# A change to a kernel

A Trainium2 kernel in Tile for eight cores. Each change is traced through the code before it is run; then its result is given, and at the end why.

## The inputs

From the reference program:

~~~python
kernel_name = 'mk_recurrent_d1_jaxref_r4_8a3611'
~~~

The reference program's inputs, by name, type and shape, before any split over the cores:

~~~text
L0_attn_x: bfloat16 [1, 4096, 256]
L0_attn_time_decay: bfloat16 [256]
L0_attn_time_first: bfloat16 [256]
L0_attn_time_mix_k: bfloat16 [1, 1, 256]
L0_attn_time_mix_v: bfloat16 [1, 1, 256]
L0_attn_time_mix_r: bfloat16 [1, 1, 256]
L0_attn_Wk: bfloat16 [256, 256]
L0_attn_Wv: bfloat16 [256, 256]
L0_attn_Wr: bfloat16 [256, 256]
L0_attn_Wo: bfloat16 [256, 256]
L0_ffn_cn_w1: bfloat16 [256, 256]
L0_ffn_cn_b1: bfloat16 [256]
L0_ffn_cn_w2: bfloat16 [256, 128]
L0_ffn_cn_b2: bfloat16 [128]
L0_ffn_cn_w3: bfloat16 [128, 64]
L0_ffn_cn_b3: bfloat16 [64]
L0_ffn_cn_w4: bfloat16 [64, 1]
L0_ffn_cn_b4: bfloat16 [1]
L0_ffn_gc_w1: bfloat16 [256, 128]
L0_ffn_gc_b1: bfloat16 [128]
L0_ffn_gc_w2: bfloat16 [128, 64]
L0_ffn_gc_b2: bfloat16 [64]
L0_ffn_gc_w3: bfloat16 [64, 1]
L0_ffn_gc_b3: bfloat16 [1]
L0_ffn_adaptive_range: bfloat16 [1]
~~~

## The kernel

This version passes the check below.

~~~python
import numpy as np
import ml_dtypes
from concourse import mybir
import concourse.bass as bass
from concourse.masks import make_identity
from concourse.libnrt import PhysicalAddress, get_dma_mask_from_physical, logical_to_physical_core_id
A = mybir.AluOpType
F = mybir.ActivationFunctionType
AX = mybir.AxisListType.X
f32 = mybir.dt.float32
bf = mybir.dt.bfloat16
LNEXP_SET = "natural_log_exp_and_others"
GELU_SET = "gelu_and_others"
EXP_SET = "exp_and_others"
def input_shard_spec():
    return {"L0_attn_x": (None, ("core_a", "core_b", "hbm"), None)}
def _rank_table():
    t = np.zeros((8, 128, 32), np.float32)
    for r in range(8):
        e = np.zeros((8, 2), np.float32)
        if r:
            e[r - 1] = 1.0
        t[r, :, 0:16] = e.reshape(-1)
        for j in range(8):
            t[r, :, 16 + j] = 512.0 * (r - 1 - j) if j < r else 0.0
            t[r, :, 24 + j] = 0.0 if j < r else 1e38
    return t
def _ramp_rows():
    n = 511 - np.arange(512)
    r = np.zeros((4, 512), np.float32)
    r[0::2] = 256 * (n // 256)
    r[1::2] = n % 256
    return r
def kernel(tc, ins, outs):
    nc = tc.nc
    with nc.allow_low_precision(reason="bf16 intermediates of a bf16 kernel"), tc.manual_schedule():
        _body(tc, nc, ins, outs[0])
def _body(tc, nc, ins, out):
    V, S, T, G, Y = nc.vector, nc.scalar, nc.tensor, nc.gpsimd, nc.sync
    I = {k.replace("L0_attn_", "").replace("L0_ffn_", ""): v[(slice(None),) * len(v.shape)] for k, v in ins.items()}
    RG = [list(range(8))]
    with tc.sbuf_pool(name="s", bufs=1) as P, \
            tc.psum_pool(name="pk", bufs=2) as PK, \
            tc.psum_pool(name="pr", bufs=1) as PR, \
            tc.psum_pool(name="ph", bufs=1) as PH, \
            tc.psum_pool(name="pm", bufs=3) as PM:
        def sb(name, shape, dt=bf):
            return P.tile(shape, dt, name=name)
        def mm(name, shape, dt=f32):
            return PM.tile(shape, dt, name=name, tag="mm")
        dump = PR.tile([128, 128], f32, name="dump", tag="tiny")
        def tiny(name, shape):
            return PR.tile(shape, f32, name=name, tag="tiny")
        def warm(n):
            for _ in range(n):
                T.matmul(dump[:, 0:128], lhsT=ident[:], rhs=ident[:], start=True, stop=True)
        xt = sb("xt", [128, 4, 256])
        xv = I["x"][0].rearrange("(n p) c -> p n c", p=128)
        Y.dma_start(out=xt[:, 0:2], in_=xv[:, 0:2])
        Y.dma_start(out=xt[:, 2:4], in_=xv[:, 2:4])
        W = {}
        def loadw(n):
            W[n] = sb("w_" + n, [128, 2, 256])
            Y.dma_start(out=W[n][:], in_=I[n].rearrange("(c p) d -> p c d", p=128))
        stA = sb("stA", [10, 128])
        stB = sb("stB", [6, 128])
        def loadrow(q, t_, row, n):
            a = I[n]
            a = a[0, 0] if len(a.shape) == 3 else a
            q.dma_start(out=t_[row:row + 2, :], in_=a.rearrange("(c p) -> c p", p=128))
        loadrow(Y, stA, 4, "time_mix_k")
        loadw("Wk")
        loadrow(Y, stA, 6, "time_mix_v")
        loadrow(Y, stA, 8, "time_mix_r")
        loadw("Wv")
        loadw("cn_w1")
        loadw("Wr")
        loadw("Wo")
        gw1 = sb("gw1", [128, 2, 128])
        Y.dma_start(out=gw1[:], in_=I["gc_w1"].rearrange("(c p) d -> p c d", p=128))
        w2 = sb("w2", [128, 2, 128])
        Y.dma_start(out=w2[:], in_=I["cn_w2"].rearrange("(c p) d -> p c d", p=128))
        w3 = sb("w3", [128, 64])
        Y.dma_start(out=w3[:], in_=I["cn_w3"])
        gw2 = sb("gw2", [128, 64])
        Y.dma_start(out=gw2[:], in_=I["gc_w2"])
        b1r = sb("b1r", [2, 128])
        Y.dma_start(out=b1r[:], in_=I["cn_b1"].rearrange("(c p) -> c p", p=128))
        brow = sb("brow", [1, 4])
        S.preload_act_table_set(LNEXP_SET)
        V.memset(stB[:], 0.0)
        eps = sb("eps", [128, 1], f32)
        V.memset(eps[:], 1e-5)
        ones = sb("ones", [128, 256])
        V.memset(ones[:], 1.0)
        sgn = sb("sgn", [128, 2], f32)
        V.memset(sgn[0:64, 0:1], -1.0)
        V.memset(sgn[64:128, 0:1], 1.0)
        V.memset(sgn[0:64, 1:2], 1.0)
        V.memset(sgn[64:128, 1:2], -1.0)
        ident = sb("ident", [128, 128])
        make_identity(nc, ident[:])
        warm(30)
        loadrow(G, stA, 0, "time_decay")
        loadrow(G, stA, 2, "time_first")
        pid = G.partition_id()
        tab = sb("tab", [128, 32], f32)
        tdram = nc.inline_tensor(_rank_table(), "rank_table")
        G.dma_start(out=tab[:], in_=tdram[bass.ds(pid, 1)].rearrange("o p k -> (o p) k"))
        rrow = sb("rrow", [4, 512])
        rdram = nc.inline_tensor(_ramp_rows().astype(ml_dtypes.bfloat16), "ramp_rows")
        G.dma_start(out=rrow[:], in_=rdram[:, :])
        ind = sb("ind", [2, 512])
        G.memset(ind[:], 1.0)
        G.affine_select(out=ind[:], in_=ind[:], compare_op=A.is_ge, fill=0.0, base=0, pattern=[[1, 512]], channel_multiplier=-256)
        G.affine_select(out=ind[:], in_=ind[:], compare_op=A.is_ge, fill=0.0, base=255, pattern=[[-1, 512]], channel_multiplier=256)
        st = sb("st", [128, 4, 6], f32)
        mv = sb("mv", [128, 4, 2], f32)
        lnv = sb("lnv", [128, 4], f32)
        rstd = sb("rstd", [128, 4], f32)
        xn = sb("xn", [128, 4, 256])
        xT = sb("xT", [128, 2, 514])
        zero = sb("zero", [128, 1], f32)
        V.memset(zero[:], 0.0)
        def stats(h):
            for i in (2 * h, 2 * h + 1):
                V.bn_stats(st[:, i], xt[:, i])
            for i in (2 * h, 2 * h + 1):
                V.bn_aggr(mv[:, i], st[:, i])
            hs = slice(2 * h, 2 * h + 2)
            S.activation(lnv[:, hs], mv[:, hs, 1], F.Ln, bias=eps[:])
            S.activation(rstd[:, hs], lnv[:, hs], F.Exp, scale=-0.5)
        def norm_tile(i):
            V.tensor_scalar(xn[:, i], xt[:, i], mv[:, i, 0:1], rstd[:, i:i + 1], A.subtract, A.mult)
            tp = mm(f"tp{i}", [128, 2, 128], bf)
            for c in range(2):
                T.transpose(tp[:, c], xn[:, i, c * 128:(c + 1) * 128], ident[:])
            return tp
        def evac(i, tp):
            V.tensor_copy(xT[:, :, 2 + i * 128:130 + i * 128], tp[:])
        WA, WB = {}, {}
        col = sb("col", [128, 10], f32)
        om = sb("om", [128, 6], f32)
        def wtrans(n, c):
            tp = mm(f"t{n}{c}", [128, 256], bf)
            for d in range(2):
                T.transpose(tp[:, d * 128:(d + 1) * 128], W[n][:, d, c * 128:(c + 1) * 128], ident[:])
            return tp
        def wevac(q, n, c, tp):
            if c == 0:
                WA[n] = sb("A" + n, [128, 2, 256])
                WB[n] = sb("B" + n, [128, 2, 256])
            S.activation(WA[n][:, c], tp[:], F.Copy, scale=col[:, 4 + 2 * q + c:5 + 2 * q + c])
            S.activation(WB[n][:, c], tp[:], F.Copy, scale=om[:, 2 * q + c:2 * q + c + 1])
        stats(0)
        stats(1)
        colp = mm("colp", [128, 10])
        T.matmul(colp[:], lhsT=stA[:], rhs=ident[0:10, 0:10], start=True, stop=True)
        wk0 = wtrans("Wk", 0)
        t0 = norm_tile(0)
        t1 = norm_tile(1)
        V.tensor_copy(col[:], colp[:])
        V.tensor_scalar(om[:], col[:, 4:10], -1.0, 1.0, A.mult, A.add)
        evac(0, t0)
        warm(3)
        t2 = norm_tile(2)
        evac(1, t1)
        ew0 = sb("ew0", [128, 2], f32)
        S.activation(ew0[:], col[:, 0:2], F.Exp)
        wevac(0, "Wk", 0, wk0)
        wk1 = wtrans("Wk", 1)
        warm(3)
        t3 = norm_tile(3)
        evac(2, t2)
        warm(3)
        wevac(0, "Wk", 1, wk1)
        evac(3, t3)
        mine1 = sb("mine1", [128, 2], f32)
        V.tensor_copy(mine1[:], xT[:, :, 513])
        ev1 = sb("ev1", [128, 8, 2], f32)
        wn0 = sb("wn0", [128, 2], f32)
        G.tensor_scalar(wn0[:], ew0[:], -1.0, None, A.mult)
        w4c = sb("w4c", [128, 2, 4])
        wb = wn0[:].unsqueeze(2).to_broadcast([128, 2, 2])
        G.tensor_copy(w4c[:, :, 0:2], wb)
        G.tensor_tensor(w4c[:, :, 2:4], wb, w4c[:, :, 0:2], A.subtract)
        w4p = mm("w4p", [4, 2, 128], bf)
        w4r = sb("w4r", [4, 2, 128])
        for c in range(2):
            T.transpose(w4p[:, c], w4c[:, c], ident[:])
        S.activation(w4r[:], w4p[:], F.Copy)
        with tc.collective(replica_groups=RG, shared_outs=[ev1[:]], sems=1) as cc:
            inc = cc.remote_dma_broadcast_einops(ev1[:], mine1[:], remote_sem=cc.sems[0], repeat="R p f -> S p R f")
            cc.wait_inc(cc.sems[0], inc, acquire=[ev1[:]])
        wn = sb("wn", [128, 2], f32)
        G.tensor_tensor(wn[:], w4c[:, :, 0], w4c[:, :, 2], A.add)
        for n, w, row in (("cn_b2", 128, 0), ("gc_b1", 128, 1), ("cn_b3", 64, 2), ("gc_b2", 64, 3)):
            G.dma_start(out=stB[row:row + 1, 0:w], in_=I[n].unsqueeze(0))
        for n, row in (("cn_w4", 4), ("gc_w3", 5)):
            G.dma_start(out=stB[row:row + 1, 0:64], in_=I[n].rearrange("p o -> o p"))
        for i, n in enumerate(("cn_b4", "gc_b3", "adaptive_range")):
            G.dma_start(out=brow[:, i:i + 1], in_=I[n].unsqueeze(0))
        k = [PK.tile([128, 512], f32, name=f"k{c}", tag="k") for c in range(2)]
        def proj(dst, n, c, ramp=False):
            cs_ = slice(c * 128, (c + 1) * 128)
            for i in range(2):
                T.matmul(dst, lhsT=WA[n][:, i, cs_], rhs=xT[:, i, 2:514], start=(i == 0), stop=False, skip_group_check=True)
            if ramp:
                T.matmul(dst, lhsT=w4r[:, c], rhs=rrow[:], start=False, stop=False, skip_group_check=True)
                for i in range(2):
                    T.matmul(dst[:, 1:512], lhsT=WB[n][:, i, cs_], rhs=xT[:, i, 2:513], start=False, stop=False, skip_group_check=True)
            else:
                for i in range(2):
                    T.matmul(dst, lhsT=WB[n][:, i, cs_], rhs=xT[:, i, 1:513], start=False, stop=(i == 1), skip_group_check=True)
        wv0 = wtrans("Wv", 0)
        proj(k[0][:], "Wk", 0, ramp=True)
        wv1 = wtrans("Wv", 1)
        wevac(1, "Wv", 0, wv0)
        proj(k[1][:], "Wk", 1, ramp=True)
        wevac(1, "Wv", 1, wv1)
        S.preload_act_table_set(EXP_SET)
        w1 = W["cn_w1"]
        w1t = sb("w1t", [128, 2, 256])
        V.tensor_scalar(w1t[:, 0], w1[:, 1], sgn[:, 0:1], None, A.mult)
        V.tensor_scalar(w1t[:, 1], w1[:, 0], sgn[:, 1:2], None, A.mult)
        X12 = sb("X12", [128, 4, 512])
        def x12(i, eng):
            xp = mm(f"x12{i}", [128, 512])
            for o, wm in ((0, w1), (256, w1t)):
                for c in range(2):
                    T.matmul(xp[:, o:o + 256], lhsT=xT[:, c, 2 + i * 128:130 + i * 128], rhs=wm[:, c], start=(c == 0), stop=(c == 1))
            if eng is S:
                S.activation(X12[:, i], xp[:], F.Copy)
            else:
                V.tensor_copy(X12[:, i], xp[:])
        pr1 = sb("pr1", [128, 8, 2], f32)
        V.tensor_tensor(pr1[:], ev1[:], tab[:, 0:16].rearrange("p (j f) -> p j f", j=8), A.mult)
        V.tensor_reduce(xT[:, :, 1], pr1[:].rearrange("p j f -> p f j"), AX, A.add)
        for c in range(2):
            for i in range(2):
                T.matmul(k[c][:, 0:1], lhsT=WB["Wk"][:, i, c * 128:(c + 1) * 128], rhs=xT[:, i, 1:2], start=False, stop=(i == 1), skip_group_check=True)
        M = sb("M", [128, 2, 513], f32)
        mine2 = sb("mine2", [128, 8], f32)
        we = sb("we", [128, 2, 512])
        v = sb("v", [128, 2, 512])
        junk = sb("junk", [128, 512])
        V.memset(M[:, :, 0], -1e38)
        for c in range(2):
            V.tensor_tensor_scan(M[:, c, 1:513], zero[:].to_broadcast([128, 512]), k[c][:], -1e38, A.add, A.max)
            V.tensor_scalar(mine2[:, 3 * c:3 * c + 1], M[:, c, 512:513], -1.0, None, A.mult)
        smp = tiny("smp", [128, 2])
        x12(0, S)
        x12(1, S)
        vps = []
        for c in range(2):
            vp = mm(f"v{c}", [128, 512])
            proj(vp[:], "Wv", c)
            vps.append(vp)
            S.activation(we[:, c], k[c][:], F.Exp, bias=mine2[:, 3 * c:3 * c + 1], accum_out=mine2[:, 3 * c + 2:3 * c + 3])
            S.activation(v[:, c], vp[:], F.Copy)
        for c in range(2):
            for i in range(4):
                T.matmul(smp[:, c:c + 1], lhsT=xn[:, i, c * 128:(c + 1) * 128], rhs=ones[:, 0:1], start=(i == 0), stop=(i == 3))
        V.tensor_copy(mine2[:, 6:8], smp[:])
        ew = sb("ew", [128, 2], f32)
        V.tensor_scalar(ew[:], wn[:], -1.0, None, A.mult)
        sgb = sb("sgb", [128, 2], f32)
        V.tensor_tensor(sgb[:], wn[:], col[:, 2:4], A.add)
        WD = sb("WD", [128, 2, 8], f32)
        for c in range(2):
            V.scalar_tensor_tensor(WD[:, c], tab[:, 16:24], ew[:, c:c + 1], tab[:, 24:32], A.mult, A.add)
        V.tensor_scalar(sgb[:], sgb[:], -0.5, None, A.mult)
        for c in range(2):
            V.tensor_tensor_reduce(junk[:], we[:, c], v[:, c], 1.0, 0.0, A.mult, A.add, accum_out=mine2[:, 3 * c + 1:3 * c + 2])
        ev2 = sb("ev2", [128, 8, 8], f32)
        with tc.collective(replica_groups=RG, shared_outs=[ev2[:]], sems=1) as cc:
            inc = cc.remote_dma_broadcast_einops(ev2[:], mine2[:], remote_sem=cc.sems[0], repeat="R p f -> S p R f")
            cc.wait_inc(cc.sems[0], inc, acquire=[ev2[:]])
        wr0 = wtrans("Wr", 0)
        wr1 = wtrans("Wr", 1)
        wevac(2, "Wr", 0, wr0)
        wevac(2, "Wr", 1, wr1)
        cbp = tiny("cbp", [128, 9])
        T.matmul(cbp[:, 0:6], lhsT=stB[:], rhs=ident[0:6, 0:6], start=True, stop=True)
        T.matmul(cbp[:, 6:9], lhsT=ones[0:1, 0:128], rhs=brow[0:1, 0:3], start=True, stop=True)
        x12(2, V)
        cb = sb("cb", [128, 4], f32)
        V.tensor_copy(cb[:], cbp[:, 0:4])
        w4b = sb("w4b", [128, 2])
        V.tensor_copy(w4b[:], cbp[:, 4:6])
        sc = sb("sc", [128, 4], f32)
        V.tensor_scalar(sc[:, 0:2], cbp[:, 6:8], 0.5, None, A.mult)
        V.tensor_scalar(sc[:, 2:3], cbp[:, 8:9], 0.3, None, A.mult)
        V.tensor_scalar(sc[:, 3:4], cbp[:, 8:9], 0.7, None, A.mult)
        arI = sb("arI", [128, 128])
        V.tensor_scalar(arI[:], ident[:], sc[:, 2:3], None, A.mult)
        h1 = [PH.tile([128, 2, 256], f32, name=f"h1{h}") for h in range(2)]
        def h1_init(h):
            T.matmul(h1[h][:].rearrange("p a b -> p (a b)"), lhsT=b1r[:], rhs=ind[:], start=True, stop=False, skip_group_check=True)
            for o in range(2):
                for c in range(2):
                    T.matmul(h1[h][:, o], lhsT=w1[:, c, o * 128:(o + 1) * 128], rhs=xT[:, c, 2 + h * 256:258 + h * 256], start=False, stop=False, skip_group_check=True)
        thr = sb("thr", [128, 2, 512])
        rps = []
        for c in range(2):
            rp = mm(f"r{c}", [128, 512])
            proj(rp[:], "Wr", c)
            rps.append(rp)
        S.activation(thr[:, 0], rps[0][:], F.Tanh, scale=0.5)
        e4 = ev2[:, :, 0:6].rearrange("p j (c s) -> p c s j", c=2)
        NL = sb("NL", [128, 2, 8], f32)
        V.tensor_tensor(NL[:], e4[:, :, 0], WD[:], A.add)
        nO = sb("nO", [128, 2], f32)
        V.tensor_reduce(nO[:], NL[:], AX, A.min)
        wt = sb("wt", [128, 2, 8], f32)
        V.tensor_tensor(wt[:], NL[:], nO[:].unsqueeze(2).to_broadcast([128, 2, 8]), A.subtract)
        Cc = sb("Cc", [128, 2], f32)
        V.scalar_tensor_tensor(Cc[:], ew[:], -512.0, nO[:], A.mult, A.subtract)
        S.activation(wt[:], wt[:], F.Exp, scale=-1.0)
        e = sb("e", [128, 2, 512], f32)
        ea = sb("ea", [128, 2, 512], f32)
        eb = sb("eb", [128, 2, 512], f32)
        A2 = sb("A2", [128, 2, 512], f32)
        B2 = sb("B2", [128, 2, 512])
        th = sb("th", [128, 2, 512], f32)
        sg = sb("sg", [128, 2, 512])
        sr = sb("sr", [128, 2, 512])
        S.activation(thr[:, 1], rps[1][:], F.Tanh, scale=0.5)
        h1_init(0)
        h1_init(1)
        WoT = sb("WoT", [128, 2, 256])
        tp = mm("tWo", [128, 2, 256], bf)
        for c in range(2):
            for d in range(2):
                T.transpose(tp[:, c, d * 128:(d + 1) * 128], W["Wo"][:, d, c * 128:(c + 1) * 128], ident[:])
        for c in range(2):
            V.scalar_tensor_tensor(e[:, c], M[:, c, 0:512], Cc[:, c:c + 1], k[c][:], A.max, A.subtract)
            V.tensor_scalar(ea[:, c], e[:, c], 0.0, None, A.min)
            V.tensor_scalar(eb[:, c], e[:, c], 0.0, None, A.max)
            S.activation(A2[:, c], ea[:, c], F.Exp)
            S.activation(B2[:, c], eb[:, c], F.Exp, scale=-1.0)
            if c == 0:
                PQ = sb("PQ", [128, 2, 2], f32)
                pq8 = sb("pq8", [128, 2, 2, 8], f32)
                for s_ in range(2):
                    V.tensor_tensor(pq8[:, :, s_], e4[:, :, 1 + s_], wt[:], A.mult)
                V.tensor_reduce(PQ[:], pq8[:], AX, A.add)
        S.preload_act_table_set(GELU_SET)
        pS = sb("pS", [128, 2, 513])
        qS = sb("qS", [128, 2, 513])
        gm = sb("gm", [128, 2])
        gms = sb("gms", [128, 2], f32)
        V.tensor_reduce(gms[:], ev2[:, :, 6:8].rearrange("p j f -> p f j"), AX, A.add)
        V.tensor_copy(pS[:, :, 0], PQ[:, :, 0])
        V.tensor_copy(qS[:, :, 0], PQ[:, :, 1])
        V.tensor_scalar(gm[:], gms[:], 1.0 / 4096, None, A.mult)
        bv = sb("bv", [128, 2, 512])
        def scan(dst, c, data, init):
            V.tensor_tensor_scan(dst[:, c, 1:513], A2[:, c], data[:, c], init, A.mult, A.add)
        tw = sb("tw", [128, 4, 256])
        cs = sb("cs", [128, 3, 4], f32)
        cd = sb("cd", [128, 4], f32)
        negc = sb("negc", [128, 4], f32)
        g1 = sb("g1", [128, 2, 2, 256])
        g2 = sb("g2", [128, 2, 256])
        g3 = sb("g3", [64, 2, 256])
        t4 = sb("t4", [128, 3, 4], f32)
        dg1 = sb("dg1", [128, 4, 128])
        dg2 = sb("dg2", [128, 2, 4, 128])
        uu = sb("uu", [128, 4, 4], f32)
        base = sb("base", [128, 1], f32)
        baseI = sb("baseI", [128, 128])
        num = sb("num", [128, 2, 512])
        den = sb("den", [128, 2, 512])
        qm = sb("qm", [128, 2, 512])
        gh1 = sb("gh1", [128, 1])
        gh2 = sb("gh2", [64, 1])
        thg = sb("thg", [128, 1], f32)
        def cyc_a(cy, h):
            if cy:
                for j in range(2):
                    t_ = 2 * h + j
                    for o in range(2):
                        osl = slice(o * 128, (o + 1) * 128)
                        x2s = slice(256 + o * 128, 256 + (o + 1) * 128)
                        dst = h1[h][:, o, j * 128:(j + 1) * 128]
                        if cy == 1:
                            T.matmul(dst, lhsT=X12[:, t_, x2s], rhs=dg1[:, t_], start=False, stop=False, skip_group_check=True)
                        else:
                            T.matmul(dst, lhsT=X12[:, t_, x2s], rhs=dg2[:, 1, t_], start=False, stop=False, skip_group_check=True)
                            T.matmul(dst, lhsT=X12[:, t_, osl], rhs=dg2[:, 0, t_], start=False, stop=True, skip_group_check=True)
            S.activation(g1[:, h], h1[h][:], F.Gelu)
        def cyc_b(cy, h):
            hp = mm(f"h2{cy}{h}", [128, 256])
            for c in range(2):
                T.matmul(hp[:], lhsT=w2[:, c], rhs=g1[:, h, c], start=(c == 0), stop=(c == 1))
            S.activation(g2[:, h], hp[:], F.Gelu, bias=cb[:, 0:1])
        def cyc_c(cy, h):
            hp = mm(f"h3{cy}{h}", [64, 256])
            T.matmul(hp[:], lhsT=w3[:], rhs=g2[:, h], start=True, stop=True)
            S.activation(g3[:, h], hp[:], F.Gelu, bias=cb[0:64, 2:3])
        def cyc_d(cy, h):
            h4p = mm(f"h4{cy}{h}", [128, 2])
            for j in range(2):
                T.matmul(h4p[:, j:j + 1], lhsT=g3[:, h, j * 128:(j + 1) * 128], rhs=w4b[0:64, 0:1], start=True, stop=True)
            hs = slice(2 * h, 2 * h + 2)
            S.activation(t4[:, cy, hs], h4p[:], F.Tanh, scale=0.5, bias=sc[:, 0:1])
        def cyc_e(cy, h):
            hs = slice(2 * h, 2 * h + 2)
            if cy == 0:
                for t_ in (2 * h, 2 * h + 1):
                    V.scalar_tensor_tensor(dg1[:, t_], arI[:], t4[:, 0, t_:t_ + 1], baseI[:], A.mult, A.add)
                G.tensor_scalar(cs[:, 0, hs], t4[:, 0, hs], sc[:, 2:3], base[:, 0:1], A.mult, A.add)
                G.tensor_scalar(negc[:, hs], cs[:, 0, hs], -1.0, None, A.mult)
            elif cy == 1:
                for t_ in (2 * h, 2 * h + 1):
                    V.scalar_tensor_tensor(dg2[:, 1, t_], arI[:], t4[:, 1, t_:t_ + 1], baseI[:], A.mult, A.add)
                    V.tensor_scalar(dg2[:, 0, t_], dg2[:, 1, t_], negc[:, t_:t_ + 1], None, A.mult)
                G.tensor_scalar(cs[:, 1, hs], t4[:, 1, hs], sc[:, 2:3], base[:, 0:1], A.mult, A.add)
                G.tensor_tensor(cd[:, hs], negc[:, hs], cs[:, 1, hs], A.mult)
                G.tensor_scalar(uu[:, 0, hs], cd[:, hs], 1.0, None, A.add)
                G.tensor_tensor(uu[:, 1, hs], cs[:, 0, hs], cs[:, 1, hs], A.add)
            else:
                V.tensor_scalar(cs[:, 2, hs], t4[:, 2, hs], sc[:, 2:3], base[:, 0:1], A.mult, A.add)
                for t_ in (2 * h, 2 * h + 1):
                    V.scalar_tensor_tensor(z[:, t_], tw3[:, t_], cs[:, 2, t_:t_ + 1], o3[:, t_], A.mult, A.add)
        z = sb("z", [128, 4, 256])
        o3 = sb("o3", [128, 4, 256])
        tw3 = sb("tw3", [128, 4, 256])
        o3a = sb("o3a", [128, 256])
        QUARTERS = ((0, 128, 1.0), (64, 192, -1.0), (128, 0, -1.0), (192, 64, 1.0))
        def out3(h):
            hs = slice(2 * h, 2 * h + 2)
            for t_ in (2 * h, 2 * h + 1):
                V.tensor_scalar(o3a[:], xn[:, t_], uu[:, 0, t_:t_ + 1], None, A.mult)
                V.scalar_tensor_tensor(o3[:, t_], tw[:, t_], uu[:, 1, t_:t_ + 1], o3a[:], A.mult, A.add)
            for dst, src, sg_ in QUARTERS:
                G.tensor_scalar(tw3[:, hs, dst:dst + 64], o3[:, hs, src:src + 64], sg_, None, A.mult)
        def sigma(c):
            S.activation(th[:, c], e[:, c], F.Tanh, scale=0.5, bias=sgb[:, c:c + 1])
            G.tensor_scalar(sg[:, c], th[:, c], 0.5, 0.5, A.mult, A.add)
        def denom(c):
            V.tensor_scalar(qm[:, c], qS[:, c, 0:512], 1.0, None, A.subtract)
            V.tensor_tensor(den[:, c], qm[:, c], sg[:, c], A.mult)
        def numer(c):
            V.tensor_tensor(num[:, c], pS[:, c, 0:512], v[:, c], A.subtract)
            V.tensor_tensor(num[:, c], num[:, c], sg[:, c], A.mult)
            V.tensor_tensor(num[:, c], num[:, c], v[:, c], A.add)
            G.tensor_tensor(num[:, c], num[:, c], sr[:, c], A.mult)
        def twist(dst, src, sg_):
            G.tensor_scalar(tw[:, :, dst:dst + 64], xn[:, :, src:src + 64], sg_, None, A.mult)
        for a_ in QUARTERS:
            twist(*a_)
        V.tensor_tensor(bv[:, 0], B2[:, 0], v[:, 0], A.mult)
        scan(qS, 0, B2, PQ[:, 0, 1:2])
        scan(pS, 0, bv, PQ[:, 0, 0:1])
        V.tensor_tensor(bv[:, 1], B2[:, 1], v[:, 1], A.mult)
        gcp0 = tiny("gcp0", [128, 1])
        for c in range(2):
            T.matmul(gcp0[:], lhsT=gw1[:, c], rhs=gm[:, c:c + 1], start=(c == 0), stop=(c == 1))
        S.activation(gh1[:], gcp0[:], F.Gelu, bias=cb[:, 1:2])
        cyc_a(0, 0)
        gcp1 = tiny("gcp1", [64, 1])
        T.matmul(gcp1[:], lhsT=gw2[:], rhs=gh1[:], start=True, stop=True)
        S.activation(gh2[:], gcp1[:], F.Gelu, bias=cb[0:64, 3:4])
        cyc_a(0, 1)
        cyc_b(0, 0)
        gcp2 = tiny("gcp2", [128, 1])
        T.matmul(gcp2[:], lhsT=w4b[0:64, 1:2].to_broadcast([64, 128]), rhs=gh2[:], start=True, stop=True)
        S.activation(thg[:], gcp2[:], F.Tanh, scale=0.5, bias=sc[:, 1:2])
        G.tensor_scalar(base[:], thg[:], sc[:, 3:4], 0.1, A.mult, A.add)
        cyc_b(0, 1)
        scan(qS, 1, B2, PQ[:, 1, 1:2])
        V.tensor_scalar(baseI[:], ident[:], base[:, 0:1], None, A.mult)
        for c in range(2):
            G.tensor_scalar(sr[:, c], thr[:, c], 0.5, 0.5, A.mult, A.add)
        cyc_c(0, 0)
        cyc_c(0, 1)
        x12(3, S)
        cyc_d(0, 0)
        cyc_d(0, 1)
        scan(pS, 1, bv, PQ[:, 1, 0:1])
        cyc_e(0, 0)
        cyc_e(0, 1)
        sigma(0)
        cyc_a(1, 0)
        sigma(1)
        cyc_a(1, 1)
        cyc_b(1, 0)
        cyc_b(1, 1)
        S.activation(WoT[:], tp[:], F.Copy, scale=0.5)
        numer(0)
        denom(0)
        cyc_c(1, 0)
        cyc_c(1, 1)
        cyc_d(1, 0)
        cyc_d(1, 1)
        cyc_e(1, 0)
        cyc_e(1, 1)
        for h in range(2):
            cyc_a(2, h)
        for h in range(2):
            cyc_b(2, h)
        out3(0)
        numer(1)
        denom(1)
        out3(1)
        for h in range(2):
            cyc_c(2, h)
        for h in range(2):
            cyc_d(2, h)
        tz = sb("tz", [128, 2, 512])
        gz = sb("gz", [128, 2, 512])
        for h in range(2):
            cyc_e(2, h)
            S.activation(tz[:, h], z[:, 2 * h:2 * h + 2].rearrange("p a b -> p (a b)"), F.Tanh, scale=0.5)
        for h in range(2):
            V.scalar_tensor_tensor(gz[:, h], tz[:, h], 1.0, z[:, 2 * h:2 * h + 2].rearrange("p a b -> p (a b)"), A.add, A.mult)
        ld = sb("ld", [128, 2, 512], f32)
        rd = sb("rd", [128, 2, 512])
        rw = sb("rw", [128, 2, 512])
        ot = [sb(f"ot{i}", [128, 256]) for i in range(4)]
        sgt = sb("sgt", [128, 4, 256])
        S.preload_act_table_set(LNEXP_SET)
        for h in range(2):
            ts_ = slice(h * 256, h * 256 + 256)
            S.activation(ld[:, :, ts_], den[:, :, ts_], F.Ln, bias=1.0)
            S.activation(rd[:, :, ts_], ld[:, :, ts_], F.Exp, scale=-1.0)
        for h in range(2):
            ts_ = slice(h * 256, h * 256 + 256)
            V.tensor_tensor(rw[:, :, ts_], num[:, :, ts_], rd[:, :, ts_], A.mult)
            for i in (2 * h, 2 * h + 1):
                sp = mm(f"sp{i}", [128, 256])
                for c in range(2):
                    T.matmul(sp[:], lhsT=rw[:, c, i * 128:(i + 1) * 128], rhs=WoT[:, c], start=(c == 0), stop=(c == 1))
                V.tensor_tensor(sgt[:, i], sp[:], gz[:, h, (i % 2) * 256:(i % 2 + 1) * 256], A.mult)
                V.tensor_tensor(ot[i][:], sgt[:, i], xt[:, i], A.add)
        rc = [sb(f"rc{i}", [128, 7, 256]) for i in range(4)]
        ov = out[0].rearrange("(r n p) c -> n p r c", r=8, p=128)
        with tc.collective(replica_groups=RG, shared_outs=[r_[:] for r_ in rc], sems=4) as cc:
            for arm in tc.SwitchCoreId([mybir.EngineType.Pool, mybir.EngineType.SP], n=512):
                r = arm.logical % 8
                first = arm.logical - r
                par = arm.node_id_4 & 1
                dst = logical_to_physical_core_id(first, par, trn_type="TRN2")
                if r == 0:
                    tot = sum(bin(get_dma_mask_from_physical(logical_to_physical_core_id(first + q, par, trn_type="TRN2"), dst)).count("1") for q in range(1, 8))
                    cc.wait_entry_barrier(synchronizes=[r_[:] for r_ in rc])
                    for i in range(4):
                        Y.dma_start(out=ov[i][:, 0], in_=ot[i][:])
                        cc.wait_inc(cc.sems[i], tot, acquire=[rc[i][:]])
                        Y.dma_start(out=ov[i][:, 1:8], in_=rc[i][:])
                else:
                    pa = PhysicalAddress.from_phys(dst, node_id=arm.node_id_4)
                    mask = get_dma_mask_from_physical(int(arm) % 128, dst)
                    for i in range(4):
                        cc.remote_dma(rc[i][:, r - 1], ot[i][:], remote_sem=cc.sems[i], pid=pa.pnc, routing_id=pa.rid, dma_engine_mask=mask)
~~~

## The check

Each version is built for the chip and then run in the instruction-level simulator with its race detector on. The run must end, and the outputs must be finite and agree with the reference within bounds. A version can fail by a data race, a semaphore race, a deadlock, NaN or inf, wrong values, a read of memory that it has not written, or a refusal by the build. The simulator fills memory that was never written with NaN and refuses most reads of bytes that still belong to an earlier tile. Tile gives a tile its slot at its first write; tiles of one tag take their slots in the order in which the code first writes them, while other ready work may be reordered; a deadlock over slots is found when the kernel is built.

## Change 1, to the kernel above

~~~diff
--- before.py
+++ after.py
@@ -56,8 +56,8 @@
                 T.matmul(dump[:, 0:128], lhsT=ident[:], rhs=ident[:], start=True, stop=True)
         xt = sb("xt", [128, 4, 256])
         xv = I["x"][0].rearrange("(n p) c -> p n c", p=128)
+        Y.dma_start(out=xt[:, 2:4], in_=xv[:, 2:4])
         Y.dma_start(out=xt[:, 0:2], in_=xv[:, 0:2])
-        Y.dma_start(out=xt[:, 2:4], in_=xv[:, 2:4])
         W = {}
         def loadw(n):
             W[n] = sb("w_" + n, [128, 2, 256])
@@ -110,10 +110,6 @@
         rrow = sb("rrow", [4, 512])
         rdram = nc.inline_tensor(_ramp_rows().astype(ml_dtypes.bfloat16), "ramp_rows")
         G.dma_start(out=rrow[:], in_=rdram[:, :])
-        ind = sb("ind", [2, 512])
-        G.memset(ind[:], 1.0)
-        G.affine_select(out=ind[:], in_=ind[:], compare_op=A.is_ge, fill=0.0, base=0, pattern=[[1, 512]], channel_multiplier=-256)
-        G.affine_select(out=ind[:], in_=ind[:], compare_op=A.is_ge, fill=0.0, base=255, pattern=[[-1, 512]], channel_multiplier=256)
         st = sb("st", [128, 4, 6], f32)
         mv = sb("mv", [128, 4, 2], f32)
         lnv = sb("lnv", [128, 4], f32)
@@ -152,32 +148,37 @@
                 WB[n] = sb("B" + n, [128, 2, 256])
             S.activation(WA[n][:, c], tp[:], F.Copy, scale=col[:, 4 + 2 * q + c:5 + 2 * q + c])
             S.activation(WB[n][:, c], tp[:], F.Copy, scale=om[:, 2 * q + c:2 * q + c + 1])
-        stats(0)
         stats(1)
+        V.bn_stats(st[:, 0], xt[:, 0])
+        V.bn_stats(st[:, 1], xt[:, 1])
         colp = mm("colp", [128, 10])
         T.matmul(colp[:], lhsT=stA[:], rhs=ident[0:10, 0:10], start=True, stop=True)
+        t3 = norm_tile(3)
+        t2 = norm_tile(2)
         wk0 = wtrans("Wk", 0)
-        t0 = norm_tile(0)
-        t1 = norm_tile(1)
+        V.bn_aggr(mv[:, 0], st[:, 0])
+        V.bn_aggr(mv[:, 1], st[:, 1])
+        S.activation(lnv[:, 0:2], mv[:, 0:2, 1], F.Ln, bias=eps[:])
+        S.activation(rstd[:, 0:2], lnv[:, 0:2], F.Exp, scale=-0.5)
         V.tensor_copy(col[:], colp[:])
         V.tensor_scalar(om[:], col[:, 4:10], -1.0, 1.0, A.mult, A.add)
-        evac(0, t0)
-        warm(3)
-        t2 = norm_tile(2)
-        evac(1, t1)
-        ew0 = sb("ew0", [128, 2], f32)
-        S.activation(ew0[:], col[:, 0:2], F.Exp)
-        wevac(0, "Wk", 0, wk0)
-        wk1 = wtrans("Wk", 1)
-        warm(3)
-        t3 = norm_tile(3)
-        evac(2, t2)
-        warm(3)
-        wevac(0, "Wk", 1, wk1)
         evac(3, t3)
         mine1 = sb("mine1", [128, 2], f32)
         V.tensor_copy(mine1[:], xT[:, :, 513])
         ev1 = sb("ev1", [128, 8, 2], f32)
+        with tc.collective(replica_groups=RG, shared_outs=[ev1[:]], sems=1) as cc:
+            inc = cc.remote_dma_broadcast_einops(ev1[:], mine1[:], remote_sem=cc.sems[0], repeat="R p f -> S p R f")
+            cc.wait_inc(cc.sems[0], inc, acquire=[ev1[:]])
+        ew0 = sb("ew0", [128, 2], f32)
+        S.activation(ew0[:], col[:, 0:2], F.Exp)
+        wevac(0, "Wk", 0, wk0)
+        t1 = norm_tile(1)
+        evac(2, t2)
+        wk1 = wtrans("Wk", 1)
+        t0 = norm_tile(0)
+        evac(1, t1)
+        wevac(0, "Wk", 1, wk1)
+        evac(0, t0)
         wn0 = sb("wn0", [128, 2], f32)
         G.tensor_scalar(wn0[:], ew0[:], -1.0, None, A.mult)
         w4c = sb("w4c", [128, 2, 4])
@@ -186,39 +187,39 @@
         G.tensor_tensor(w4c[:, :, 2:4], wb, w4c[:, :, 0:2], A.subtract)
         w4p = mm("w4p", [4, 2, 128], bf)
         w4r = sb("w4r", [4, 2, 128])
+        wn = sb("wn", [128, 2], f32)
+        G.tensor_tensor(wn[:], w4c[:, :, 0], w4c[:, :, 2], A.add)
+        wv0 = wtrans("Wv", 0)
         for c in range(2):
             T.transpose(w4p[:, c], w4c[:, c], ident[:])
         S.activation(w4r[:], w4p[:], F.Copy)
-        with tc.collective(replica_groups=RG, shared_outs=[ev1[:]], sems=1) as cc:
-            inc = cc.remote_dma_broadcast_einops(ev1[:], mine1[:], remote_sem=cc.sems[0], repeat="R p f -> S p R f")
-            cc.wait_inc(cc.sems[0], inc, acquire=[ev1[:]])
-        wn = sb("wn", [128, 2], f32)
-        G.tensor_tensor(wn[:], w4c[:, :, 0], w4c[:, :, 2], A.add)
+        wevac(1, "Wv", 0, wv0)
         for n, w, row in (("cn_b2", 128, 0), ("gc_b1", 128, 1), ("cn_b3", 64, 2), ("gc_b2", 64, 3)):
             G.dma_start(out=stB[row:row + 1, 0:w], in_=I[n].unsqueeze(0))
         for n, row in (("cn_w4", 4), ("gc_w3", 5)):
             G.dma_start(out=stB[row:row + 1, 0:64], in_=I[n].rearrange("p o -> o p"))
         for i, n in enumerate(("cn_b4", "gc_b3", "adaptive_range")):
             G.dma_start(out=brow[:, i:i + 1], in_=I[n].unsqueeze(0))
+        ind = sb("ind", [2, 512])
+        G.memset(ind[:], 1.0)
+        G.affine_select(out=ind[:], in_=ind[:], compare_op=A.is_ge, fill=0.0, base=0, pattern=[[1, 512]], channel_multiplier=-256)
+        G.affine_select(out=ind[:], in_=ind[:], compare_op=A.is_ge, fill=0.0, base=255, pattern=[[-1, 512]], channel_multiplier=256)
         k = [PK.tile([128, 512], f32, name=f"k{c}", tag="k") for c in range(2)]
         def proj(dst, n, c, ramp=False):
             cs_ = slice(c * 128, (c + 1) * 128)
             for i in range(2):
                 T.matmul(dst, lhsT=WA[n][:, i, cs_], rhs=xT[:, i, 2:514], start=(i == 0), stop=False, skip_group_check=True)
+            for i in range(2):
+                T.matmul(dst, lhsT=WB[n][:, i, cs_], rhs=xT[:, i, 1:513], start=False, stop=(i == 1 and not ramp), skip_group_check=True)
             if ramp:
-                T.matmul(dst, lhsT=w4r[:, c], rhs=rrow[:], start=False, stop=False, skip_group_check=True)
-                for i in range(2):
-                    T.matmul(dst[:, 1:512], lhsT=WB[n][:, i, cs_], rhs=xT[:, i, 2:513], start=False, stop=False, skip_group_check=True)
-            else:
-                for i in range(2):
-                    T.matmul(dst, lhsT=WB[n][:, i, cs_], rhs=xT[:, i, 1:513], start=False, stop=(i == 1), skip_group_check=True)
-        wv0 = wtrans("Wv", 0)
+                T.matmul(dst, lhsT=w4r[:, c], rhs=rrow[:], start=False, stop=True, skip_group_check=True)
+        pr1 = sb("pr1", [128, 8, 2], f32)
+        V.tensor_tensor(pr1[:], ev1[:], tab[:, 0:16].rearrange("p (j f) -> p j f", j=8), A.mult)
+        V.tensor_reduce(xT[:, :, 1], pr1[:].rearrange("p j f -> p f j"), AX, A.add)
         proj(k[0][:], "Wk", 0, ramp=True)
         wv1 = wtrans("Wv", 1)
-        wevac(1, "Wv", 0, wv0)
         proj(k[1][:], "Wk", 1, ramp=True)
         wevac(1, "Wv", 1, wv1)
-        S.preload_act_table_set(EXP_SET)
         w1 = W["cn_w1"]
         w1t = sb("w1t", [128, 2, 256])
         V.tensor_scalar(w1t[:, 0], w1[:, 1], sgn[:, 0:1], None, A.mult)
@@ -233,12 +234,6 @@
                 S.activation(X12[:, i], xp[:], F.Copy)
             else:
                 V.tensor_copy(X12[:, i], xp[:])
-        pr1 = sb("pr1", [128, 8, 2], f32)
-        V.tensor_tensor(pr1[:], ev1[:], tab[:, 0:16].rearrange("p (j f) -> p j f", j=8), A.mult)
-        V.tensor_reduce(xT[:, :, 1], pr1[:].rearrange("p j f -> p f j"), AX, A.add)
-        for c in range(2):
-            for i in range(2):
-                T.matmul(k[c][:, 0:1], lhsT=WB["Wk"][:, i, c * 128:(c + 1) * 128], rhs=xT[:, i, 1:2], start=False, stop=(i == 1), skip_group_check=True)
         M = sb("M", [128, 2, 513], f32)
         mine2 = sb("mine2", [128, 8], f32)
         we = sb("we", [128, 2, 512])
@@ -249,8 +244,6 @@
             V.tensor_tensor_scan(M[:, c, 1:513], zero[:].to_broadcast([128, 512]), k[c][:], -1e38, A.add, A.max)
             V.tensor_scalar(mine2[:, 3 * c:3 * c + 1], M[:, c, 512:513], -1.0, None, A.mult)
         smp = tiny("smp", [128, 2])
-        x12(0, S)
-        x12(1, S)
         vps = []
         for c in range(2):
             vp = mm(f"v{c}", [128, 512])
@@ -261,29 +254,30 @@
         for c in range(2):
             for i in range(4):
                 T.matmul(smp[:, c:c + 1], lhsT=xn[:, i, c * 128:(c + 1) * 128], rhs=ones[:, 0:1], start=(i == 0), stop=(i == 3))
+        V.tensor_tensor_reduce(junk[:], we[:, 0], v[:, 0], 1.0, 0.0, A.mult, A.add, accum_out=mine2[:, 1:2])
         V.tensor_copy(mine2[:, 6:8], smp[:])
         ew = sb("ew", [128, 2], f32)
         V.tensor_scalar(ew[:], wn[:], -1.0, None, A.mult)
         sgb = sb("sgb", [128, 2], f32)
         V.tensor_tensor(sgb[:], wn[:], col[:, 2:4], A.add)
+        V.tensor_tensor_reduce(junk[:], we[:, 1], v[:, 1], 1.0, 0.0, A.mult, A.add, accum_out=mine2[:, 4:5])
         WD = sb("WD", [128, 2, 8], f32)
         for c in range(2):
             V.scalar_tensor_tensor(WD[:, c], tab[:, 16:24], ew[:, c:c + 1], tab[:, 24:32], A.mult, A.add)
         V.tensor_scalar(sgb[:], sgb[:], -0.5, None, A.mult)
-        for c in range(2):
-            V.tensor_tensor_reduce(junk[:], we[:, c], v[:, c], 1.0, 0.0, A.mult, A.add, accum_out=mine2[:, 3 * c + 1:3 * c + 2])
         ev2 = sb("ev2", [128, 8, 8], f32)
         with tc.collective(replica_groups=RG, shared_outs=[ev2[:]], sems=1) as cc:
             inc = cc.remote_dma_broadcast_einops(ev2[:], mine2[:], remote_sem=cc.sems[0], repeat="R p f -> S p R f")
             cc.wait_inc(cc.sems[0], inc, acquire=[ev2[:]])
+        x12(0, V)
         wr0 = wtrans("Wr", 0)
+        wevac(2, "Wr", 0, wr0)
         wr1 = wtrans("Wr", 1)
-        wevac(2, "Wr", 0, wr0)
         wevac(2, "Wr", 1, wr1)
+        x12(1, S)
         cbp = tiny("cbp", [128, 9])
         T.matmul(cbp[:, 0:6], lhsT=stB[:], rhs=ident[0:6, 0:6], start=True, stop=True)
         T.matmul(cbp[:, 6:9], lhsT=ones[0:1, 0:128], rhs=brow[0:1, 0:3], start=True, stop=True)
-        x12(2, V)
         cb = sb("cb", [128, 4], f32)
         V.tensor_copy(cb[:], cbp[:, 0:4])
         w4b = sb("w4b", [128, 2])
@@ -300,13 +294,9 @@
             for o in range(2):
                 for c in range(2):
                     T.matmul(h1[h][:, o], lhsT=w1[:, c, o * 128:(o + 1) * 128], rhs=xT[:, c, 2 + h * 256:258 + h * 256], start=False, stop=False, skip_group_check=True)
+        h1_init(0)
+        h1_init(1)
         thr = sb("thr", [128, 2, 512])
-        rps = []
-        for c in range(2):
-            rp = mm(f"r{c}", [128, 512])
-            proj(rp[:], "Wr", c)
-            rps.append(rp)
-        S.activation(thr[:, 0], rps[0][:], F.Tanh, scale=0.5)
         e4 = ev2[:, :, 0:6].rearrange("p j (c s) -> p c s j", c=2)
         NL = sb("NL", [128, 2, 8], f32)
         V.tensor_tensor(NL[:], e4[:, :, 0], WD[:], A.add)
@@ -325,9 +315,7 @@
         th = sb("th", [128, 2, 512], f32)
         sg = sb("sg", [128, 2, 512])
         sr = sb("sr", [128, 2, 512])
-        S.activation(thr[:, 1], rps[1][:], F.Tanh, scale=0.5)
-        h1_init(0)
-        h1_init(1)
+        x12(2, S)
         WoT = sb("WoT", [128, 2, 256])
         tp = mm("tWo", [128, 2, 256], bf)
         for c in range(2):
@@ -340,11 +328,18 @@
             S.activation(A2[:, c], ea[:, c], F.Exp)
             S.activation(B2[:, c], eb[:, c], F.Exp, scale=-1.0)
             if c == 0:
-                PQ = sb("PQ", [128, 2, 2], f32)
-                pq8 = sb("pq8", [128, 2, 2, 8], f32)
-                for s_ in range(2):
-                    V.tensor_tensor(pq8[:, :, s_], e4[:, :, 1 + s_], wt[:], A.mult)
-                V.tensor_reduce(PQ[:], pq8[:], AX, A.add)
+                S.activation(WoT[:], tp[:], F.Copy, scale=0.5)
+        PQ = sb("PQ", [128, 2, 2], f32)
+        pq8 = sb("pq8", [128, 2, 2, 8], f32)
+        for s_ in range(2):
+            V.tensor_tensor(pq8[:, :, s_], e4[:, :, 1 + s_], wt[:], A.mult)
+        V.tensor_reduce(PQ[:], pq8[:], AX, A.add)
+        x12(3, S)
+        rps = []
+        for c in range(2):
+            rp = PK.tile([128, 512], f32, name=f"r{c}", tag="k")
+            proj(rp[:], "Wr", c)
+            rps.append(rp)
         S.preload_act_table_set(GELU_SET)
         pS = sb("pS", [128, 2, 513])
         qS = sb("qS", [128, 2, 513])
@@ -420,33 +415,46 @@
                 G.tensor_tensor(cd[:, hs], negc[:, hs], cs[:, 1, hs], A.mult)
                 G.tensor_scalar(uu[:, 0, hs], cd[:, hs], 1.0, None, A.add)
                 G.tensor_tensor(uu[:, 1, hs], cs[:, 0, hs], cs[:, 1, hs], A.add)
+                G.tensor_tensor(uu[:, 2, hs], negc[:, hs], cs[:, 1, hs], A.subtract)
             else:
                 V.tensor_scalar(cs[:, 2, hs], t4[:, 2, hs], sc[:, 2:3], base[:, 0:1], A.mult, A.add)
+                V.tensor_tensor(tm[:, 0, hs], cs[:, 2, hs], uu[:, 2, hs], A.mult)
+                V.tensor_tensor(tm[:, 1, hs], cs[:, 2, hs], uu[:, 0, hs], A.mult)
+                V.tensor_tensor(ab3[:, :, hs], tm[:, :, hs], uu[:, 0:2, hs], A.add)
                 for t_ in (2 * h, 2 * h + 1):
-                    V.scalar_tensor_tensor(z[:, t_], tw3[:, t_], cs[:, 2, t_:t_ + 1], o3[:, t_], A.mult, A.add)
-        z = sb("z", [128, 4, 256])
-        o3 = sb("o3", [128, 4, 256])
-        tw3 = sb("tw3", [128, 4, 256])
-        o3a = sb("o3a", [128, 256])
+                    for s_ in range(2):
+                        V.tensor_scalar(dg3[:, s_, t_], ident[:], ab3[:, s_, t_:t_ + 1], None, A.mult)
+        ab3 = sb("ab3", [128, 2, 4], f32)
+        tm = sb("tm", [128, 2, 4], f32)
+        dg3 = sb("dg3", [128, 2, 4, 128])
         QUARTERS = ((0, 128, 1.0), (64, 192, -1.0), (128, 0, -1.0), (192, 64, 1.0))
-        def out3(h):
-            hs = slice(2 * h, 2 * h + 2)
-            for t_ in (2 * h, 2 * h + 1):
-                V.tensor_scalar(o3a[:], xn[:, t_], uu[:, 0, t_:t_ + 1], None, A.mult)
-                V.scalar_tensor_tensor(o3[:, t_], tw[:, t_], uu[:, 1, t_:t_ + 1], o3a[:], A.mult, A.add)
-            for dst, src, sg_ in QUARTERS:
-                G.tensor_scalar(tw3[:, hs, dst:dst + 64], o3[:, hs, src:src + 64], sg_, None, A.mult)
         def sigma(c):
             S.activation(th[:, c], e[:, c], F.Tanh, scale=0.5, bias=sgb[:, c:c + 1])
             G.tensor_scalar(sg[:, c], th[:, c], 0.5, 0.5, A.mult, A.add)
+        def diff(c):
+            V.tensor_tensor(num[:, c], pS[:, c, 0:512], v[:, c], A.subtract)
         def denom(c):
             V.tensor_scalar(qm[:, c], qS[:, c, 0:512], 1.0, None, A.subtract)
             V.tensor_tensor(den[:, c], qm[:, c], sg[:, c], A.mult)
         def numer(c):
-            V.tensor_tensor(num[:, c], pS[:, c, 0:512], v[:, c], A.subtract)
             V.tensor_tensor(num[:, c], num[:, c], sg[:, c], A.mult)
             V.tensor_tensor(num[:, c], num[:, c], v[:, c], A.add)
             G.tensor_tensor(num[:, c], num[:, c], sr[:, c], A.mult)
+        den1 = sb("den1", [128, 2, 256], f32)
+        rd = sb("rd", [128, 2, 512])
+        rw = sb("rw", [128, 2, 512])
+        def recip(c):
+            V.tensor_scalar(den1[:, c], den[:, c, 0:256], 1.0, None, A.add)
+            V.reciprocal(rd[:, c, 0:256], den1[:, c])
+        def rwkv(h):
+            ts_ = slice(h * 256, h * 256 + 256)
+            V.tensor_tensor(rw[:, :, ts_], num[:, :, ts_], rd[:, :, ts_], A.mult)
+            sp = mm(f"sp{h}", [128, 2, 256])
+            for j in range(2):
+                i = 2 * h + j
+                for c in range(2):
+                    T.matmul(sp[:, j], lhsT=rw[:, c, i * 128:(i + 1) * 128], rhs=WoT[:, c], start=(c == 0), stop=(c == 1))
+            return sp
         def twist(dst, src, sg_):
             G.tensor_scalar(tw[:, :, dst:dst + 64], xn[:, :, src:src + 64], sg_, None, A.mult)
         for a_ in QUARTERS:
@@ -472,11 +480,11 @@
         cyc_b(0, 1)
         scan(qS, 1, B2, PQ[:, 1, 1:2])
         V.tensor_scalar(baseI[:], ident[:], base[:, 0:1], None, A.mult)
-        for c in range(2):
+        def thr_(c):
+            S.activation(thr[:, c], rps[c][:], F.Tanh, scale=0.5)
             G.tensor_scalar(sr[:, c], thr[:, c], 0.5, 0.5, A.mult, A.add)
         cyc_c(0, 0)
         cyc_c(0, 1)
-        x12(3, S)
         cyc_d(0, 0)
         cyc_d(0, 1)
         scan(pS, 1, bv, PQ[:, 1, 0:1])
@@ -486,55 +494,63 @@
         cyc_a(1, 0)
         sigma(1)
         cyc_a(1, 1)
+        diff(0)
+        diff(1)
         cyc_b(1, 0)
         cyc_b(1, 1)
-        S.activation(WoT[:], tp[:], F.Copy, scale=0.5)
+        thr_(0)
+        denom(0)
         numer(0)
-        denom(0)
+        recip(0)
         cyc_c(1, 0)
         cyc_c(1, 1)
         cyc_d(1, 0)
         cyc_d(1, 1)
         cyc_e(1, 0)
         cyc_e(1, 1)
+        thr_(1)
         for h in range(2):
             cyc_a(2, h)
         for h in range(2):
             cyc_b(2, h)
-        out3(0)
+        denom(1)
         numer(1)
-        denom(1)
-        out3(1)
+        recip(1)
         for h in range(2):
             cyc_c(2, h)
         for h in range(2):
             cyc_d(2, h)
+        sp0 = rwkv(0)
         tz = sb("tz", [128, 2, 512])
-        gz = sb("gz", [128, 2, 512])
+        mz = sb("mz", [128, 512])
+        gz = sb("gz", [128, 512])
+        ot = [sb(f"ot{i}", [128, 256]) for i in range(4)]
+        sgt = sb("sgt", [128, 4, 256])
+        zf = []
         for h in range(2):
             cyc_e(2, h)
-            S.activation(tz[:, h], z[:, 2 * h:2 * h + 2].rearrange("p a b -> p (a b)"), F.Tanh, scale=0.5)
-        for h in range(2):
-            V.scalar_tensor_tensor(gz[:, h], tz[:, h], 1.0, z[:, 2 * h:2 * h + 2].rearrange("p a b -> p (a b)"), A.add, A.mult)
-        ld = sb("ld", [128, 2, 512], f32)
-        rd = sb("rd", [128, 2, 512])
-        rw = sb("rw", [128, 2, 512])
-        ot = [sb(f"ot{i}", [128, 256]) for i in range(4)]
-        sgt = sb("sgt", [128, 4, 256])
+            zp = PK.tile([128, 2, 256], f32, name=f"z{h}", tag="k")
+            for j in range(2):
+                T.matmul(zp[:, j], lhsT=dg3[:, 0, 2 * h + j], rhs=xn[:, 2 * h + j], start=True, stop=False)
+                T.matmul(zp[:, j], lhsT=dg3[:, 1, 2 * h + j], rhs=tw[:, 2 * h + j], start=False, stop=True)
+            zf.append(zp[:].rearrange("p a b -> p (a b)"))
+            S.activation(tz[:, h], zf[h], F.Tanh, scale=0.5)
+            if h == 0:
+                sps = sb("sps", [128, 512])
+                S.activation(sps[:], sp0[:].rearrange("p a b -> p (a b)"), F.Copy)
+        V.tensor_tensor(mz[:], sps[:], zf[0], A.mult)
+        for i in range(2):
+            V.scalar_tensor_tensor(sgt[:, i], tz[:, 0, i * 256:(i + 1) * 256], 1.0, mz[:, i * 256:(i + 1) * 256], A.add, A.mult)
+            V.tensor_tensor(ot[i][:], sgt[:, i], xt[:, i], A.add)
+        V.scalar_tensor_tensor(gz[:], tz[:, 1], 1.0, zf[1], A.add, A.mult)
+        ld = sb("ld", [128, 2, 256], f32)
         S.preload_act_table_set(LNEXP_SET)
-        for h in range(2):
-            ts_ = slice(h * 256, h * 256 + 256)
-            S.activation(ld[:, :, ts_], den[:, :, ts_], F.Ln, bias=1.0)
-            S.activation(rd[:, :, ts_], ld[:, :, ts_], F.Exp, scale=-1.0)
-        for h in range(2):
-            ts_ = slice(h * 256, h * 256 + 256)
-            V.tensor_tensor(rw[:, :, ts_], num[:, :, ts_], rd[:, :, ts_], A.mult)
-            for i in (2 * h, 2 * h + 1):
-                sp = mm(f"sp{i}", [128, 256])
-                for c in range(2):
-                    T.matmul(sp[:], lhsT=rw[:, c, i * 128:(i + 1) * 128], rhs=WoT[:, c], start=(c == 0), stop=(c == 1))
-                V.tensor_tensor(sgt[:, i], sp[:], gz[:, h, (i % 2) * 256:(i % 2 + 1) * 256], A.mult)
-                V.tensor_tensor(ot[i][:], sgt[:, i], xt[:, i], A.add)
+        S.activation(ld[:], den[:, :, 256:512], F.Ln, bias=1.0)
+        S.activation(rd[:, :, 256:512], ld[:], F.Exp, scale=-1.0)
+        sp1 = rwkv(1)
+        for i in (2, 3):
+            V.tensor_tensor(sgt[:, i], sp1[:, i - 2], gz[:, (i - 2) * 256:(i - 1) * 256], A.mult)
+            V.tensor_tensor(ot[i][:], sgt[:, i], xt[:, i], A.add)
         rc = [sb(f"rc{i}", [128, 7, 256]) for i in range(4)]
         ov = out[0].rearrange("(r n p) c -> n p r c", r=8, p=128)
         with tc.collective(replica_groups=RG, shared_outs=[r_[:] for r_ in rc], sems=4) as cc:
~~~

### Trace

1. Hunks in diff order.
 - The `xt` half loads swap.
 - `ind` moves to after the first collective, on G.
 - The front end runs tiles 3, 2, 1, 0. The ev1 collective moves up. `warm(3)` calls go. The "mm" tag order changes.
 - `w4p` is written after `wv0`. `proj` with ramp now uses `xT[:, i, 1:513]`. `pr1` and its reduce into `xT[:, :, 1]` move ahead of `proj`, and the late column-0 fix-up matmuls go.
 - The EXP_SET preload goes. The x12 calls move. `tensor_tensor_reduce` is split in two.
 - `h1_init` moves earlier. r0 and r1 move from tag "mm" to PK tag "k", as do the new z0 and z1.
 - out3, z, o3 and tw3 are replaced by `uu[:, 2]`, `tm`, `ab3`, `dg3` and PE products.
 - New names `den1`, `mz`, `sps`; `recip` and `rwkv` are added; `gz` and `ld` shrink.

2. Statistics order. Does anything read `rstd[:, 0:2]` or `mv[:, 0:2]` before it is written? `norm_tile(3)` and `(2)` use indices 2 and 3, written by `stats(1)`. The aggregates for 0 and 1 and `S.activation(rstd[:, 0:2], ...)` come before `norm_tile(1)` and `(0)`. `xn` gets all four tiles, and `xT` columns 2 to 513 are all evacuated before `proj`. The `xt` halves are disjoint, each read by its own tile indices.

3. Slots of "mm", three buffers, in first-write order, likely: colp 0, tp3 1, tp2 2, wk0 0, tp1 1, wk1 2, tp0 0, wv0 1, w4p 2, wv1 0, v0 2, v1 1. Is each earlier reader written before the new writer?
 - wk0 reuses colp, but `V.tensor_copy(col[:], colp[:])` stands after `wtrans("Wk", 0)`. That would hang only if the V copy depended on wk0. On V the copy follows `bn_aggr` 0 and 1 and the two norm `tensor_scalar`s, none of which reads wk0, and colp's matmul is ahead on PE. The PE simply waits.
 - tp1 after `evac(3, t3)`; wk1 after `evac(2, t2)`; tp0 after `wevac(0, "Wk", 0, wk0)`; wv0 after `evac(1, t1)`; w4p after wevac of wk1; wv1 after `evac(0, t0)`; v0 after the `w4r` copy; v1 after wevac of wv0.
 No cycle arises. The tile() call of w4p before wv0 is harmless, since a slot is given at first write.

4. Middle slots, likely: x12_0 0 (wv1 evacuated), wr0 2 (v0 copied), wr1 1, x12_1 0 after the V copy of x12_0, x12_2 2 after wevac of wr0, tWo 1 after wevac of wr1, x12_3 0, h2 of cycle 0 on 2 and 1. Slot 1 needs tWo's reader, now `S.activation(WoT[:], tp[:], ...)` inside the c == 0 branch, ahead of the cycles. At the end sp0 stays until `S.activation(sps[:], ...)`, and between them no other mm tile is made; sp1 follows. This order closes.

5. Tag "k", two buffers: k0, k1, r0, r1, z0, z1. r0's `proj` follows both `scalar_tensor_tensor(e[:, c], ..., k[c][:], ...)`, the last readers of k. z0 needs `thr_(0)`, z1 needs `thr_(1)`; both stand before the `cyc_e(2, h)` loop. Does `thr_` wait on anything later on PE? It reads `rps[c]`, whose matmuls precede every cycle. No hang. "tiny" stays dump, smp, cbp, gcp0..2, each read before the next writer. The bank total stays 2 + 1 + 2 + 3 = 8.

6. First collective. `mine1` needs only evac 3, that is V and PE work written earlier. Could a wait stop the send? The send is written before `cc.wait_inc`, and nothing the send needs comes after. The following G work (`wn0`, `w4c`) feeds `w4p`; PE waits there, but no core's send depends on it. `tab`, `rrow` and the first two `stA` rows are loaded before. The engine that holds the wait is not printed; whichever holds it, the order above has no cycle.

7. `proj` with column 1. Full-width WB reads `xT[:, i, 1:513]`, so column 1 must be written first. `V.tensor_reduce(xT[:, :, 1], ...)` is now before `proj(k[0][:], ...)`. Trips for k0: WA i=0 start=True, WA i=1, WB i=0, WB i=1 with stop False, w4r with stop True. Five products cover what the old seven did. Rank 0 has zero weights, so column 1 is 0. Values agree.

8. Tables. With EXP_SET gone, Exp and Copy run under LNEXP_SET; the Trainium skill's ScalarE page puts exp and ln together in that set and copy in every set. The thr Tanh moves after the GELU preload, where other Tanh calls already run. No uncovered function shows.

9. mine2 columns: 0 and 3 from the scan, 2 and 5 from the Exp accumulations, 1 and 4 from the two reduces, 6 and 7 from smp. All eight are written before the broadcast. `junk` is rewritten by the same engine and its contents are unused.

10. Gate algebra. Twisting twice by QUARTERS: block 0 becomes tw[128:192] = -x[0:64]; block 64 becomes -tw[192:256] = -x[64:128]; the others also negate. So z = x(uu0 - c2·uu1) + tw(uu1 + c2·uu0). The code has `uu[:, 2]` = negc - c1 = -(c0 + c1), tm0 = c2·uu2, tm1 = c2·uu0, and `ab3` adds uu0 and uu1. Both coefficients match. `dg3` is a diagonal per token tile, so diag.T @ xn scales rows. The coefficient is rounded to bf16, about 2^-9 relative, while the sum stays fp32 where z was bf16 before.

11. PSUM halves. zp and sp each fill one 2 KiB bank; j = 1's start=True clears bits over the bank. Does it ruin j = 0? The Trainium skill's PSUM page says bits, not data, are cleared, and j = 0's group has already ended. Closed.

12. Operands and first reads. mz reads sps (SBUF) and zf[0] (PSUM); gz reads tz and zf[1]; sgt reads sp1 and gz: one PSUM tensor input each. G reads only thr, th, cs and uu, in SBUF. `recip(0)` and `(1)` write `rd[:, c, 0:256]` before `rwkv(0)`; Ln/Exp write 256:512 before `rwkv(1)`. den is (q-1)·sg, so adding 1.0 equals the Ln bias of 1.0. `diff` comes before `numer`, after both pS scans; sr is written by `thr_` before each `numer`. WoT's factor 0.5 is present before `rwkv`. The h = 0 output (tz+1)·z·sp equals the old product.

13. Space: z, o3, tw3 (6 KiB), o3a and half each of gz and ld go; dg3, den1, mz and sps add about 6 KiB. No growth of note. `ind` is written before `h1_init` reads it.

14. Weighing: no fault found. The riskiest access is the PK reuse by r and z, closed by `thr_(0)` and `thr_(1)` ahead of the z matmuls; next is the read of xT column 1, closed by the moved reduce. The version is expected to pass, with residual doubt over unseen collective internals and bf16 diagonal rounding.

Verdict before the run: it passes the check (chance of passing: 87 in 100).

### Result

The version passed the check.

## Why change 1 passed

A near version read memory that it had not written, or went out of bounds:

~~~text
concourse.bass_interp.WorkerFailure: Worker process crashed during simulation: 1 (exit code 1), 2 (exit code 1), 3 (exit code 1), 4 (exit code 1), 5 (exit code 1), 6 (exit code 1), 7 (exit code 1), 8 (exit code 1)
Worker 1 raised RuntimeError: Attempt to read data for sbuf tensor thr_417 (id: 65) accessed memory that's uninitialized
(The other workers' errors are in this exception's `raised`, and on stderr.)
~~~

From that version to this one:

~~~diff
--- before.py
+++ after.py
@@ -481,6 +481,4 @@
         scan(qS, 1, B2, PQ[:, 1, 1:2])
         V.tensor_scalar(baseI[:], ident[:], base[:, 0:1], None, A.mult)
-        for c in range(2):
-            G.tensor_scalar(sr[:, c], thr[:, c], 0.5, 0.5, A.mult, A.add)
         def thr_(c):
             S.activation(thr[:, c], rps[c][:], F.Tanh, scale=0.5)
~~~

The place that the near version broke is the first read of `thr`. The change deletes both early writes, `S.activation(thr[:, 0], rps[0][:], F.Tanh, scale=0.5)` and its twin for `thr[:, 1]`. The only writer left is inside `thr_(c)`, called as `thr_(0)` and `thr_(1)` after the second-cycle work has begun.

The near version kept the old loop `for c in range(2):` with `G.tensor_scalar(sr[:, c], thr[:, c], 0.5, 0.5, A.mult, A.add)` ahead of `def thr_(c):`. That loop ran before any call of `thr_`, so the Pool engine read bytes nobody had written. The message names the tensor: `sbuf tensor thr_417`, "accessed memory that's uninitialized". The rule comes from the check itself: a version can fail by a read of memory that it has not written, and this read by Pool did.

The passing version drops those two lines. In `thr_` the activation stands directly before the Pool read of `thr` that fills `sr`, a dependency that Tile orders by itself, and `thr_(0)` and `thr_(1)` precede `numer(0)` and `numer(1)`, which read `sr`. The source, `rps`, is filled by `proj(rp[:], "Wr", c)` in PK buffers, and these are reused by `z0` and `z1` only after both `thr_` calls.

On a chip. No chip run of this version is shown, and a pass in the simulator leaves that open.

The trace in hindsight. The forecast was right. Step 12's "sr is written by `thr_` before each `numer`", with step 5's `thr_` placement, covers the deciding order; the first read of `thr` itself was never traced, and step 8 notes the move of its Tanh writers only for the tables. False in step 12: "G reads only thr, th, cs and uu"; Pool writes `uu` but does not read it, and it also reads `ew0`, `wn0`, `w4c`, `ind`, `xn`, `num`, `sr`, `t4`, `negc`, `cd`, `thg`, `sc` and `base`, all in SBUF. False in step 6: "the first two `stA` rows"; the G loads fill rows 0 to 3, four rows. Also false there: that `mine1` needs only "V and PE work"; the `rstd` that `norm_tile(3)` reads is made by ScalarE's Ln and Exp. False in step 5: "each read before the next writer"; `dump` is never read. Step 6 also left open which engine holds the wait: by default `cc.wait_inc` holds none, and later accesses of `ev1` wait. The pass settles, in the simulator, the doubts over collective internals and bf16 rounding.

To carry over. When a tile's only writer moves into a helper that is called later, check that every old reader moved or was deleted with it, and that the helper's first call precedes the first read of what it produces.
